# A change to a kernel

A Trainium2 kernel in raw Bass. Each change is traced through the code before it is run; then its result is given, and at the end why.

## The inputs

From the reference program:

~~~python
kernel_name = 'mk_gnn_ffn_d1_gnn_r64_27c195'
_drawn_inputs = setup_inputs
def setup_inputs(seed: int=0):
    np.random.seed(seed)
    _w = jnp.asarray
    def _rec_inputs():
        import jax
        import jax.numpy as jnp
        _gk = jax.random.key(seed)
        x = -0.0003713 + 1 * jax.random.normal(jax.random.fold_in(_gk, 1), (50000, 256), jnp.float32)
        src = jax.random.randint(jax.random.fold_in(_gk, 2), (25000,), 0, 50000, jnp.int32)
        dst = jax.random.randint(jax.random.fold_in(_gk, 3), (25000,), 0, 50000, jnp.int32)
        _o = jnp.argsort(dst, stable=True)
        src = src[_o]
        dst = dst[_o]
        edge_weight = 0.00107675 + 0.999702 * jax.random.normal(jax.random.fold_in(_gk, 12), (25000,), jnp.float32)
        return (x, src, dst, edge_weight)
    x, src, dst, edge_weight = _rec_inputs()
    def _L0_gnn_setup():
        import jax, jax.numpy as jnp
        import numpy as np
        N = 50000
        NNZ = 12500
        D = 256
        key = jax.random.key(seed)
        k1, k2, k3, k4 = jax.random.split(key, 4)
        m = jax.random.normal(k1, (N, D), dtype=jnp.float32)
        row = jnp.sort(jax.random.randint(k2, (NNZ,), 0, N))
        col = jax.random.randint(k3, (NNZ,), 0, N)
        vals = jax.random.normal(k4, (NNZ,), dtype=jnp.float32)
        return {'m': m, 'row': row, 'col': col, 'vals': vals}
    _L0_gnn_all = _L0_gnn_setup()
    _L0_gnn_in = {k: v for k, v in _L0_gnn_all.items() if k in ()}
    del _L0_gnn_all
    def _L0_ffn_setup():
        import math
        import jax, jax.numpy as jnp
        import numpy as np
        CAPACITY_FACTOR = 1.25
        key = jax.random.key(seed)
        ks = jax.random.split(key, 5)
        B, L, D, F, E = (8, 128, 256, 1024, 8)
        h = jax.random.normal(ks[0], (B, L, D), dtype=jnp.float32)
        gate_w = jax.random.normal(ks[1], (D, E), dtype=jnp.float32) * 0.02
        gate_b = jnp.zeros((E,), dtype=jnp.float32)
        w1 = jax.random.normal(ks[2], (E, D, F), dtype=jnp.float32) * (1.0 / math.sqrt(D))
        b1 = jnp.zeros((E, F), dtype=jnp.float32)
        w2 = jax.random.normal(ks[3], (E, F, D), dtype=jnp.float32) * (1.0 / math.sqrt(F))
        b2 = jnp.zeros((E, D), dtype=jnp.float32)
        return {'h': h, 'gate_w': gate_w, 'gate_b': gate_b, 'w1': w1, 'b1': b1, 'w2': w2, 'b2': b2}
    _L0_ffn_all = _L0_ffn_setup()
    _L0_ffn_in = {k: v for k, v in _L0_ffn_all.items() if k in ('gate_w', 'gate_b', 'w1', 'b1', 'w2', 'b2')}
    del _L0_ffn_all
    return {'x': x, 'src': src, 'dst': dst, 'edge_weight': edge_weight, 'L0_ffn_gate_w': _L0_ffn_in['gate_w'], 'L0_ffn_gate_b': _L0_ffn_in['gate_b'], 'L0_ffn_w1': _L0_ffn_in['w1'], 'L0_ffn_b1': _L0_ffn_in['b1'], 'L0_ffn_w2': _L0_ffn_in['w2'], 'L0_ffn_b2': _L0_ffn_in['b2']}
def setup_inputs(seed=0):
    import zlib
    import numpy as np
    out = dict(_drawn_inputs(seed))
    spreads = {'L0_ffn_gate_b': (0.0, 0.1), 'L0_ffn_b1': (0.0, 0.742), 'L0_ffn_b2': (0.0, 0.524)}
    factors = {}
    for name, (base, spread) in spreads.items():
        noise = np.random.default_rng([zlib.crc32(name.encode()), seed]).standard_normal(out[name].shape)
        drawn = base * np.exp(spread * noise) if base else spread * noise
        out[name] = jnp.asarray(drawn.astype(out[name].dtype))
    for name, factor in factors.items():
        out[name] = (out[name] * factor).astype(out[name].dtype)
    return out
~~~

## The kernel

This version passes the check below. Parts that the changes do not touch are left out, as marked.

~~~python
import math
from contextlib import ExitStack
import concourse.bass as bass
from concourse import mybir
ALU = mybir.AluOpType
ACT = mybir.ActivationFunctionType
AX = mybir.AxisListType
F32 = mybir.dt.float32
F32R = mybir.dt.float32r
F16 = mybir.dt.float16
I32 = mybir.dt.int32
U8 = mybir.dt.uint8
P = 128
G = 8
STEP = G * P
# ... lines 16 to 22 stand in the diff
        self.base, self.n = base, 0
    def inc(self):
        self.n += 1
        return 1
    def now(self):
        return self.base + self.n
HOLD = 6
INPUTS = 3
# ... lines 31 to 38 left out
def edge_and_constants(nc, ctx, t):
    x, src, dst, weight = t["x"], t["src"], t["dst"], t["weight"]
    agg = t["agg"]
    N, D = x.shape
# ... lines 43 to 49 left out
    def sb(name, shape, dt):
        return ctx.enter_context(nc.sbuf_tensor(name, shape, dt))
    def sem(name):
        return ctx.enter_context(nc.semaphore(name))
# ... lines 54 to 64 left out
    stats = sb("e_stats", [P, G, 6], F32)
    mv = sb("e_mv", [P, 2, G, 2], F32)
    std = sb("e_std", [P, 2, G], F32)
# ... lines 68 to 74 left out
    shift = sb("shift", [P, G], F32)
    target = sb("target", [P, HOLD, G], I32)
    ones, before, ident, eps = t["ones"], t["before"], t["ident"], t["eps"]
    ps_sum = ctx.enter_context(nc.psum_tensor("ps_sum", [P, G, D], F32))
    ps_cnt = ctx.enter_context(nc.psum_tensor("ps_cnt", [P, 512], F32))
    weights_loaded = sem("weights_loaded")
    set_up = sem("set_up")
    pool_set = sem("pool_set")
    agg_zeroed = sem("agg_zeroed")
    idx_loaded = [sem(f"idx_loaded{r}") for r in range(INPUTS)]
    gathered = [sem(f"gathered{r}") for r in range(INPUTS)]
# ... lines 86 to 96 left out
    step = sem("e_step")
# ... lines 98 to 105 left out
    with nc.Block() as block:
        @block.sync
        def _(sp):
            def load(i, r):
                s, h = HOLD * i + r, r % INPUTS
                if not (isinstance(i, int) and s < INPUTS):
                    sp.wait_ge(edge_done, s + 1 - INPUTS)
                b = base_of(i, r)
                sp.dma_start(dst_col[:, h, :], row_view(dst[bass.ds(b, STEP)])).then_inc(idx_loaded[h], 16)
                sp.dma_start(src_col[:, h, :], row_view(src[bass.ds(b, STEP)])).then_inc(idx_loaded[h], 16)
                sp.dma_start(w_col[:, h, :], row_view(weight[bass.ds(b, STEP)])).then_inc(idx_loaded[h], 16)
                sp.dma_start(src_row[:, h, :], src[bass.ds(b, STEP)].partition_broadcast(P))\
                    .then_inc(idx_loaded[h], 16)
            steps(sp, S, HOLD, load)
            w1, w2, raw = t["w1"], t["w2"], t["raw"]
            WF = raw.shape[1] // 2
# ... lines 122 to 127 left out
        def _(pool):
# ... lines 129 to 132 left out
            pool.affine_select(out=before[:], in_=before[:], compare_op=ALU.is_gt, fill=0.0, base=0,
                               pattern=[[1, P]], channel_multiplier=-1).then_inc(pool_set, 1)
            pool.affine_select(out=ident[:], in_=ident[:], compare_op=ALU.not_equal, fill=1.0, base=0,
                               pattern=[[-1, P]], channel_multiplier=1).then_inc(pool_set, 1)
            def gather(i, r):
                s, h = HOLD * i + r, r % INPUTS
                pool.wait_ge(idx_loaded[h], 64 * (turn(i, r) + 1))
                pool.nop(nofuse=True)
                if not (isinstance(i, int) and s < INPUTS):
                    pool.wait_ge(edge_done, s + 1 - INPUTS)
                    pool.nop(nofuse=True)
                for c in range(G):
                    pool.indirect_dma_start(
                        out=rows[:, h, c, :], out_offset=None, in_=x[:, :],
                        in_offset=bass.IndirectOffsetOnAxis(ap=dst_col[:, h, c:c + 1], axis=0),
                    ).then_inc(gathered[h], 16)
# ... lines 149 to 218 left out
        def _(v):
# ... lines 220 to 226 left out
            def masks(h, q, chunks):
                for c in chunks:
                    last = v.tensor_scalar(same[:, h, c, :], src_row[:, q, :], srcf[:, h, c:c + 1], None,
                                           ALU.is_equal)
                return last
            def body(i, r):
# ... lines 233 to 238 left out
                for c in range(G):
                    last = v.bn_stats(stats[:, c, :], rows[:, q, c, :])
# ... lines 241 to 243 left out
                for c in range(G):
                    last = v.bn_aggr(mv[:, h, c, :], stats[:, c, :])
# ... lines 246 to 264 left out
                for c in range(G):
                    last = v.tensor_tensor(earlier[:, h, c, :],
# ... lines 267 to 270 left out
                for c in range(G):
                    last = v.tensor_scalar(msg[:, h, c, :], norm16[:, h, c, :], w32[:, h, c:c + 1], None, ALU.mult)
# ... lines 273 to 283 left out
        def _(pe):
            def body(i, r):
# ... lines 286 to 290 left out
                for c in range(G):
                    for b in range(c):
                        pe.matmul(ps_cnt[:, c:c + 1], seen(b, c), ones[:, 0:1], start=(b == 0), stop=False)
                    last = pe.matmul(ps_cnt[:, c:c + 1], earlier[:, h, c, :], ones[:, 0:1],
# ... lines 295 to 297 left out
                for k in range(BANKS):
                    if not (isinstance(i, int) and s == 0):
                        pe.wait_ge(sums_out, BANKS * (s - 1) + k + 1)
                    for c in range(k * PER_BANK, (k + 1) * PER_BANK):
                        for b in range(G):
                            last = pe.matmul(ps_sum[:, c, :], seen(b, c), msg[:, h, b, :],
# ... lines 304 to 306 left out
def route_tokens(nc, ctx, t):
    x, agg, slots, out = t["x"], t["agg"], t["slots"], t["out"]
    gate_w, gate_b = t["gate_w"], t["gate_b"]
    N, D = x.shape
    E = gate_w.shape[1]
    KD = D // P
    W = slots.shape[1]
    C, QUEUE = t["C"], t["QUEUE"]
    S = -(-N // STEP)
    LAST = S - 1
    REPEATED = S * STEP - N
    assert LAST % RING == 0
    def base_of(i, r):
        s = RING * i + r
        return N - STEP if (isinstance(i, int) and s == LAST) else i * (RING * STEP) + r * STEP
    def sb(name, shape, dt):
        return ctx.enter_context(nc.sbuf_tensor(name, shape, dt))
    def sem(name):
# ... lines 325 to 331 stand in the diff
    gb = sb("gb", [P, E], F32)
    stats = sb("t_stats", [P, G, 6], F32)
    mv = sb("t_mv", [P, 2, G, 2], F32)
    std = sb("t_std", [P, 2, G], F32)
    shift = sb("t_shift", [P, 2, G], F32)
    token_i = sb("token_i", [P, G], I32)
    token = sb("token", [P, G], F32)
    expert_i = sb("expert_i", [P, E], I32)
    expert = sb("expert", [P, E], F32)
# ... lines 341 to 346 stand in the diff
    best = sb("best", [P, G], F32)
    hot = sb("hot", [P, 2, G, E], F16)
    place = sb("place", [P, 2, G + 1, E], F32)
    kept_hot = sb("kept_hot", [P, G, E], F32)
    own = sb("own", [P, G, E], F32)
    kept = sb("kept", [P, G], F32)
    where = sb("where", [P, G], F32)
    slot_i = sb("slot_i", [P, RING, G], I32)
    ones, before, ident, eps = t["ones"], t["before"], t["ident"], t["eps"]
    ps_T = ctx.enter_context(nc.psum_tensor("ps_T", [P, G * KD, P], F32))
    ps_L = ctx.enter_context(nc.psum_tensor("ps_L", [P, 512], F32))
    ps_R = ctx.enter_context(nc.psum_tensor("ps_R", [P, 512], F32))
    logits = ps_L[:, 0:G * E].rearrange("p (g e) -> p g e", g=G)
    ranks = ps_R[:, 0:(G + 1) * E].rearrange("p (g e) -> p g e", g=G + 1)
    bound_i = sb("bound_i", [1, E, t["UMAX"]], I32)
# ... lines 362 to 367 left out
    first_unit, first_row, first_blank = t["first_unit"], t["first_row"], t["first_blank"]
    consts = sem("t_consts")
    split = sem("t_split")
    pool_set = sem("t_pool_set")
    loaded = [sem(f"t_loaded{r}") for r in range(2)]
    x1_ready = sem("x1_ready")
# ... lines 374 to 385 left out
    step = sem("t_step")
# ... lines 387 to 389 left out
    with nc.Block() as block:
        @block.sync
        def _(sp):
            sp.dma_start(gw[:], gate_w.rearrange("(k p) e -> p k e", p=P)).then_inc(consts, 16)
            sp.dma_start(gb[:], gate_b.partition_broadcast(P)).then_inc(consts, 16)
            def load(i, r):
                s = RING * i + r
# ... lines 397 to 409 stand in the diff
                load(0, r)
                store(0, r - 1, base_of(0, r - 1))
            with sp.Fori(1, S // RING) as i:
                for r in range(RING):
                    load(i, r)
# ... lines 415 to 419 left out
            load(n, 0)
            store(n - 1, RING - 1, base_of(n - 1, RING - 1))
            sp.wait_ge(out_written[RING - 1], 16 * n)
            store(n, 0, base_of(n, 0))
            for r in range(RING):
# ... lines 425 to 445 stand in the diff
                pool.wait_ge(sent[r], 16 * G * (S // RING + (r < S % RING)))
        @block.scalar
        def _(act):
            def body(i, r):
# ... lines 450 to 452 left out
                act.activation(std[:, q, :], mv[:, q, :, 1], ACT.Sqrt, bias=eps[:, 0:1]).then_inc(std_ready, 1)
                act.wait_ge(norm_ready, s + 1)
                if not (isinstance(i, int) and s < 2):
                    act.wait_ge(turned, BANKS * (s - 1))
                act.nop(nofuse=True)
                def copy(k):
                    if k == 0 and not (isinstance(i, int) and s < 1):
                        act.wait_ge(gated, s)
                    act.wait_ge(turned, BANKS * s + k + 1)
                    part = slice(k * PER_BANK, (k + 1) * PER_BANK)
# ... lines 463 to 470 stand in the diff
                copy(BANKS - 1)
            steps(act, S, RING, body)
        @block.tensor
        def _(pe):
            def rank(i, r):
                s = RING * i + r
                q = r % 2
# ... lines 478 to 487 stand in the diff
                pe.wait_ge(hT_ready, BANKS * s + k + 1)
                if not (isinstance(i, int) and isinstance(s, int) and s < 1):
                    pe.wait_ge(hot_ready, s)
                else:
                    pe.wait_ge(consts, 32)
                for g in range(k * G // BANKS, (k + 1) * G // BANKS):
                    for kd in range(KD):
                        last = pe.matmul(logits[:, g, :], hT[:, g * KD + kd, :], gw[:, kd, :],
                                         start=(kd == 0), stop=(kd == KD - 1))
                if k == BANKS - 1:
                    last.then_inc(gated, 1)
            def body(i, r):
                s = RING * i + r
                q = r % 2
                for k in range(BANKS):
                    pe.wait_ge(h_ready, BANKS * s + k + 1)
                    if not (isinstance(i, int) and s < 1):
                        pe.wait_ge(hT_ready, BANKS * (s - 1) + k + 1)
                    for n in range(k * PER_BANK, (k + 1) * PER_BANK):
                        g, kd = divmod(n, KD)
                        last = pe.transpose(ps_T[:, n, :], h[:, q, g, kd * P:(kd + 1) * P], ident[:])
                    last.then_inc(turned, 1)
                    if k == 1 and not (isinstance(i, int) and s < 1):
                        rank(*((i, r - 1) if r else (i - 1, RING - 1)))
                    if k:
                        gate(s, k - 1, i)
                gate(s, BANKS - 1, i)
            steps(pe, S, RING, body)
# ... lines 516 to 526 stand in the diff
            v.tensor_scalar(prefer[:], expert[:], -1.0, float(E), ALU.mult, ALU.add)
            v.tensor_scalar(limit[:], expert[:], float(QUEUE), float(C), ALU.mult, ALU.add)
            v.tensor_scalar(place[:, 1, G, :], expert[:], float(QUEUE), None, ALU.mult).then_inc(step, 1)
            v.wait_ge(step, 2)
# ... lines 531 to 534 left out
            def statistics(i, r, n):
                s = RING * i + r
                q = r % 2
                last_step = isinstance(i, int) and s == LAST
                v.wait_ge(loaded[q], 32 * ((RING // 2) * i + r // 2 + 1))
# ... lines 540 to 551 stand in the diff
                else:
                    v.engine_nop().then_inc(step, n.inc())
                v.wait_ge(step, n.now())
                v.nop(nofuse=True)
                for g in range(G):
                    last = v.bn_aggr(mv[:, q, g, :], stats[:, g, :])
                last.then_inc(stats_ready, 1)
# ... lines 559 to 573 stand in the diff
                s = RING * i + r
                q = r % 2
                last_step = isinstance(i, int) and s == LAST
                v.wait_ge(gated, s + 1)
                v.tensor_tensor(lg[:], logits, gb[:].unsqueeze(1).broadcast_to([P, G, E]), ALU.add)\
                    .then_inc(step_b, n.inc())
# ... lines 580 to 586 stand in the diff
                v.scalar_tensor_tensor(out=cand[:], in0=less, scalar=0.0,
                                       in1=prefer[:].unsqueeze(1).broadcast_to([P, G, E]),
                                       op0=ALU.is_equal, op1=ALU.mult).then_inc(step_b, n.inc())
                v.wait_ge(step_b, n.now())
                v.tensor_reduce(best[:], cand[:], AX.X, ALU.max).then_inc(step_b, n.inc())
                v.wait_ge(step_b, n.now())
                if last_step:
                    v.tensor_tensor(own[:], cand[:], best[:].unsqueeze(2).broadcast_to([P, G, E]), ALU.is_equal)\
                        .then_inc(step_b, n.inc())
                    v.wait_ge(step_b, n.now())
                    v.tensor_tensor(hot[:, q], own[:], fresh[:].unsqueeze(2).broadcast_to([P, G, E]), ALU.mult)\
                        .then_inc(hot_ready, 1)
                else:
                    v.tensor_tensor(hot[:, q], cand[:], best[:].unsqueeze(2).broadcast_to([P, G, E]), ALU.is_equal)\
                        .then_inc(hot_ready, 1)
                    v.engine_nop().then_inc(step_b, n.inc())
            def slot(i, r, n):
# ... lines 604 to 614 left out
                v.tensor_tensor(kept_hot[:], kept_hot[:], hot[:, q], ALU.mult).then_inc(step_b, n.inc())
                v.tensor_reduce(where[:], own[:], AX.X, ALU.add).then_inc(step_b, n.inc())
                v.wait_ge(step_b, n.now())
                v.tensor_reduce(kept[:], kept_hot[:], AX.X, ALU.add).then_inc(step_b, n.inc())
                v.wait_ge(step_b, n.now())
                v.scalar_tensor_tensor(out=where[:], in0=kept[:], scalar=-FLAG, in1=where[:],
                                       op0=ALU.mult, op1=ALU.add).then_inc(step_b, n.inc())
                v.wait_ge(step_b, n.now())
                v.tensor_scalar(slot_i[:, r, :], where[:], FLAG, None, ALU.add).then_inc(slot_ready, 1)
                assert n.n == PER_B - CHOICE, n.n
            def body(i, r):
# ... lines 626 to 628 left out
                scales(i, r, a)
                if not (isinstance(i, int) and s == 0):
                    choice(*steps_before(i, r, 1), Count((s - 1) * PER_B))
            steps(v, S, RING, body)
            n = LAST // RING
# ... lines 634 to 639 stand in the diff
            v.wait_ge(step, n.now())
            v.scalar_tensor_tensor(out=queued[:], in0=expert[0:1, :], scalar=-float(QUEUE), in1=filled[:],
                                   op0=ALU.mult, op1=ALU.add).then_inc(step, n.inc())
            v.wait_ge(step, n.now())
            v.tensor_tensor(over[:], queued[:].unsqueeze(2).broadcast_to([1, E, t["UMAX"]]), bound_i[:], ALU.is_gt)\
                .then_inc(step, n.inc())
            v.wait_ge(step, n.now())
            v.tensor_reduce(count[:], over[:], AX.X, ALU.add).then_inc(step, n.inc())
            v.memset(begin[:], 0.0).then_inc(step, n.inc())
            v.wait_ge(step, n.now())
            for e in range(E):
                v.scalar_tensor_tensor(out=begin[:, e + 1:e + 2], in0=count[:, e:e + 1], scalar=1.0,
                                       in1=begin[:, e:e + 1], op0=ALU.max, op1=ALU.add).then_inc(step, n.inc())
                v.wait_ge(step, n.now())
            v.tensor_scalar(offset[:], expert[0:1, :], float(QUEUE), None, ALU.mult).then_inc(step, n.inc())
            v.wait_ge(step, n.now())
            v.scalar_tensor_tensor(out=offset[:], in0=begin[:, 0:E], scalar=-float(t["UNIT"]), in1=offset[:],
                                   op0=ALU.mult, op1=ALU.add).then_inc(step, n.inc())
            v.wait_ge(step, n.now())
# ... lines 659 to 664 stand in the diff
    first_unit, first_row, first_blank = t["first_unit"], t["first_row"], t["first_blank"]
    E, D, F = w1.shape
    N = out.shape[0]
    W = slots.shape[1]
    QUEUE, UNIT, UMAX = t["QUEUE"], t["UNIT"], t["UMAX"]
    KD, KF = D // P, F // P
    SUB = UNIT // P
    WF = KD * F
    assert KF * D == WF and E >= 6 and E % 2 == 0
    HUGE = 1e4
    def sb(name, shape, dt):
        return ctx.enter_context(nc.sbuf_tensor(name, shape, dt))
    def sem(name):
        return ctx.enter_context(nc.semaphore(name))
    raw, whi, wlo = t["raw"], t["whi"], t["wlo"]
    b1r = sb("b1r", [E * KF, P], F32)
    b1c = sb("b1c", [P, E * KF], F32)
# ... lines 682 to 690 stand in the diff
    xlo = sb("xlo", [P, KD, UNIT], F32R)
    hm = sb("hm", [P, KF, UNIT], F32)
    hhi = sb("hhi", [P, KF, UNIT], F32R)
    hlo = sb("hlo", [P, KF, UNIT], F32R)
    ex = sb("ex", [P, SUB, E], F32)
    total = sb("total", [P, SUB], F32)
    prob = sb("prob", [P, SUB], F32)
    y = sb("y", [P, SUB, D], F32)
    low = sb("low", [P, SUB, D], F32)
    finite = sb("finite", [P, SUB, D], U8)
    yo = sb("yo", [P, SUB, D], F32)
    ident = t["ident"]
    ps_T = ctx.enter_context(nc.psum_tensor("u_T", [P, KD, UNIT], F32))
    ps_H = ctx.enter_context(nc.psum_tensor("u_H", [P, 2, UNIT], F32))
    ps_Y = ctx.enter_context(nc.psum_tensor("u_Y", [P, SUB, 512], F32))
    b1_loaded = sem("b1_loaded")
# ... lines 707 to 719 stand in the diff
    ex_ready = sem("ex_ready")
    prob_ready = sem("prob_ready")
    turned = sem("u_turned")
# ... lines 723 to 725 left out
    relu_done = sem("relu_done")
    hhi_ready = sem("hhi_ready")
    hid_ready = sem("hid_ready")
# ... lines 729 to 737 stand in the diff
    def experts(eng, body):
        def one(e, buf):
            begin = eng.value_load(first_unit[0:1, bass.ds(e, 1)], min_val=0, max_val=(E - 1) * UMAX)
            end = eng.value_load(first_unit[0:1, bass.ds(e + 1, 1)], min_val=1, max_val=E * UMAX)
# ... lines 742 to 748 left out
    with nc.Block() as block:
        @block.sync
        def _(sp):
# ... lines 752 to 764 stand in the diff
                if not (isinstance(e, int) and e == E - 1):
# ... lines 766 to 784 stand in the diff
                pool.dma_start(raw[:, 0:WF].rearrange("p (k f) -> p k f", k=KD),
                               w1[bass.ds(e, 1)].rearrange("o (k p) f -> (o p) k f", p=P)).then_inc(raw_loaded, 16)
                pool.dma_start(raw[:, WF:2 * WF].rearrange("p (k d) -> p k d", k=KF),
                               w2[bass.ds(e, 1)].rearrange("o (k p) d -> (o p) k d", p=P)).then_inc(raw_loaded, 16)
            def split_weights(e, buf):
                pool.wait_ge(raw_loaded, 32 * e)
                pool.nop(nofuse=True)
                pool.tensor_copy(whi[:, buf, :], raw[:]).then_inc(split, 1)
                pool.wait_ge(split, 2 * e + 1)
                pool.tensor_tensor(wlo[:, buf, :], raw[:], whi[:, buf, :].bitcast(F32), ALU.subtract)\
# ... lines 795 to 802 stand in the diff
                    split_weights(e + 1, 1 - buf)
                if not (isinstance(e, int) and e >= E - 2):
                    pool.wait_ge(split, 2 * (e + 2))
# ... lines 806 to 811 stand in the diff
                        pool.indirect_dma_start(
                            out=out[:, :], out_offset=bass.IndirectOffsetOnAxis(ap=token[:, s:s + 1], axis=0),
                            in_=yo[:, s, :], in_offset=None, bounds_check=N - 1, oob_is_err=False,
                        ).then_inc(y_sent, 16)
                    pool.wait_ge(y_sent, 16 * SUB * (u + 1))
# ... lines 817 to 825 stand in the diff
            def expert(e, buf, begin, end):
                act.activation(b1e[:], b1c[:, bass.ds(e * KF, KF)], ACT.Copy).then_inc(b1_own, 1)
# ... lines 828 to 837 stand in the diff
                        act.activation(hm[:, f, :], ps_H[:, f % 2, :], ACT.Relu, bias=b1e[:, f:f + 1])\
                            .then_inc(relu_done, 1)
                        act.wait_ge(relu_done, KF * u + (f + 1 + SEED["relu_done"]))
# ... lines 841 to 846 stand in the diff
        def _(v):
            v.memset(blank[:], 0.0).then_inc(blank_set, 1)
# ... lines 849 to 868 stand in the diff
                v.tensor_tensor(xlo[:], ps_T[:], xhi[:].bitcast(F32), ALU.subtract).then_inc(x_ready, 1)
            def expert(e, buf, begin, end):
                v.tensor_copy(b2e[:], b2b[:, bass.ds(e, 1), :].rearrange("p o d -> p (o d)")).then_inc(b2_own, 1)
                v.wait_ge(b2_own, e + 1)
                v.nop(nofuse=True)
                with v.Fori(begin, end) as u:
                    c = Count(u * PER)
                    normalise(u + 1)
                    for f in range(KF):
                        v.wait_ge(hhi_ready, KF * u + (f + 1))
                        v.tensor_tensor(hlo[:, f, :], hm[:, f, :], hhi[:, f, :].bitcast(F32), ALU.subtract)\
                            .then_inc(hid_ready, 1)
                    v.wait_ge(ex_ready, u + 1)
                    v.tensor_reduce(total[:], ex[:], AX.X, ALU.add).then_inc(step, c.inc())
                    lower(u + 1)
                    v.wait_ge(step, c.now())
                    v.reciprocal(prob[:], total[:]).then_inc(prob_ready, 1)
                    v.wait_ge(second_done, u + 1)
                    for s in range(SUB):
                        last = v.tensor_tensor(y[:, s, :], ps_Y[:, s, 0:D], b2e[:], ALU.add)
                    last.then_inc(y_read, 1)
                    v.wait_ge(prob_ready, u + 1 + SEED["prob_ready"])
                    v.wait_ge(y_read, u + 1 + SEED["y_read"])
                    for s in range(SUB):
                        last = v.tensor_scalar(y[:, s, :], y[:, s, :], prob[:, s:s + 1], None, ALU.mult)
                    last.then_inc(step, c.inc())
                    v.wait_ge(step, c.now())
# ... lines 896 to 902 stand in the diff
                    v.wait_ge(step, c.now())
# ... lines 904 to 910 stand in the diff
            v.wait_ge(b2_loaded, 16)
            experts(v, expert)
        @block.tensor
        def _(pe):
            pe.wait_ge(b1_loaded, 16)
# ... lines 916 to 922 stand in the diff
                    for k in range(KD):
                        last = pe.transpose(ps_T[:, k, s * P:(s + 1) * P], hn[:, s, k * P:(k + 1) * P], ident[:])
                last.then_inc(turned, 1)
            transposes(0)
            def expert(e, buf, begin, end):
                pe.wait_ge(split, 2 * (e + 1))
                pe.nop(nofuse=True)
                with pe.Fori(begin, end) as u:
                    pe.wait_ge(x_ready, u + 1)
                    for f in range(KF):
                        pe.wait_ge(relu_done, KF * u + (f - 1 + SEED["relu_done"]))
                        passes = [(w, a, k) for k in range(KD) for w, a in ((whi, xhi), (whi, xlo), (wlo, xhi))]
                        for j, (w, a, k) in enumerate(passes):
                            last = pe.matmul(ps_H[:, f % 2, :], w1_at(w, buf, k, f), a[:, k, :],
                                             start=(j == 0), stop=(j == len(passes) - 1))
                        last.then_inc(first_done, 1)
                    transposes(u + 1)
                    pe.wait_ge(y_read, u + SEED["y_read"])
                    for f in range(KF):
                        pe.wait_ge(hid_ready, KF * u + (f + 1 + SEED["hid_ready"]))
                        for s in range(SUB):
                            cols = slice(s * P, (s + 1) * P)
                            for j, (a, w) in enumerate(((hhi, whi), (hhi, wlo), (hlo, whi))):
                                last = pe.matmul(ps_Y[:, s, 0:D], a[:, f, cols], w2_at(w, buf, f),
                                                 start=(f == 0 and j == 0), stop=(f == KF - 1 and j == 2))
                    last.then_inc(second_done, 1)
            experts(pe, expert)
def build_program(nc, x, src, dst, edge_weight, gate_w, gate_b, w1, b1, w2, b2, out):
    N, D = x.shape
    E = gate_w.shape[1]
    C = max(1, math.ceil(CAPACITY_FACTOR * N / E))
    UNIT = 4 * P
    UMAX = -(-C // UNIT)
    QUEUE = (UMAX + 1) * UNIT
    W = LOGIT + E
    AGG = -(-(N + STEP) // (16 * P)) * (16 * P)
    t = dict(x=x, src=src, dst=dst, weight=edge_weight, gate_w=gate_w, gate_b=gate_b, w1=w1, b1=b1,
             w2=w2, b2=b2, out=out, C=C, QUEUE=QUEUE, UNIT=UNIT, UMAX=UMAX)
    t["agg"] = nc.dram_tensor("agg", (AGG, D), F16, kind="Internal").ap()
    t["slots"] = nc.dram_tensor("slots", (E * QUEUE, W), F32, kind="Internal").ap()
    with ExitStack() as outer:
        t["ident"] = outer.enter_context(nc.sbuf_tensor("ident", [P, P], F32))
        t["before"] = outer.enter_context(nc.sbuf_tensor("before", [P, P], F16))
        t["ones"] = outer.enter_context(nc.sbuf_tensor("ones", [P, P], F16))
        t["eps"] = outer.enter_context(nc.sbuf_tensor("eps", [P, 1], F32))
        for name, n in (("first_unit", E + 1), ("first_row", E), ("first_blank", E)):
            t[name] = outer.enter_context(nc.sbuf_tensor(name, [1, n], I32))
        WF = w1.shape[1] * w1.shape[2] // P
        t["raw"] = outer.enter_context(nc.sbuf_tensor("raw", [P, 2 * WF], F32))
        with ExitStack() as ctx:
            edge_and_constants(nc, ctx, t)
        t["whi"] = outer.enter_context(nc.sbuf_tensor("whi", [P, 2, 2 * WF], F32R))
        t["wlo"] = outer.enter_context(nc.sbuf_tensor("wlo", [P, 2, 2 * WF], F32R))
# ... lines 976 to 995 left out
~~~

## The check

Each version is built for the chip and then run in the instruction-level simulator with its race detector on. The run must end, and the outputs must be finite and agree with the reference within bounds. A version can fail by a data race, a semaphore race, a deadlock, NaN or inf, wrong values, a read of memory that it has not written, or a refusal by the build. The simulator fills memory that was never written with NaN and refuses most reads of bytes that still belong to an earlier tile.

## Change 1, to the kernel above

~~~diff
--- before.py
+++ after.py
@@ -16,7 +16,7 @@
 EPS = 1e-5
 CAPACITY_FACTOR = 1.25
 FLAG = float(1 << 20)
-MEAN, RSTD, TOKEN, LOGIT = 256, 257, 258, 259
+MEAN, RSTD, TOKEN, LOGIT = 0, 1, 2, 3
 RING = 4
 class Count:
     def __init__(self, base):
@@ -325,7 +325,8 @@
         return ctx.enter_context(nc.semaphore(name))
     xt = sb("xt", [P, 2, G, D], F32)
     at = sb("at", [P, 2, G, D], F16)
-    pay = sb("pay", [P, RING, G, W], F32)
+    x1 = sb("x1", [P, RING, G, D], F32)
+    rec = sb("rec", [P, RING, G, W], F32)
     h = sb("h", [P, 2, G, D], F32)
     hT = sb("hT", [P, G * KD, P], F32)
     gw = sb("gw", [P, KD, E], F32)
@@ -341,6 +342,7 @@
     prefer = sb("prefer", [P, E], F32)
     limit = sb("limit", [P, E], F32)
     fresh = sb("fresh", [P, G], F16)
+    upto = sb("upto", [P, P], F16)
     lg = sb("lg", [P, G, E], F32)
     cand = sb("cand", [P, G, E], F32)
     top = sb("top", [P, G], F32)
@@ -397,13 +399,13 @@
                 if not (isinstance(i, int) and s < 2):
                     sp.wait_ge(x1_ready, s - 1)
                 b = base_of(i, r)
-                sp.dma_start(xt[:, r % 2], x[bass.ds(b, STEP), :].rearrange("(g p) d -> p g d", p=P))\
+                sp.dma_start(xt[:, r % 2], x[bass.ds(b, STEP), :].rearrange("(p g) d -> p g d", g=G))\
                     .then_inc(loaded[r % 2], 16)
-                sp.dma_start(at[:, r % 2], agg[bass.ds(b, STEP), :].rearrange("(g p) d -> p g d", p=P))\
+                sp.dma_start(at[:, r % 2], agg[bass.ds(b, STEP), :].rearrange("(p g) d -> p g d", g=G))\
                     .then_inc(loaded[r % 2], 16)
             def store(i, r, b):
                 sp.wait_ge(x1_ready, RING * i + r + 1)
-                sp.dma_start(out[bass.ds(b, STEP), :].rearrange("(g p) d -> p g d", p=P), pay[:, r, :, 0:D])\
+                sp.dma_start(out[bass.ds(b, STEP), :].rearrange("(p g) d -> p g d", g=G), x1[:, r])\
                     .then_inc(out_written[r], 16)
             load(0, 0)
             for r in range(1, RING):
@@ -425,21 +427,24 @@
                 sp.wait_ge(out_written[r], 16 * (n + (r == 0)))
         @block.gpsimd
         def _(pool):
-            pool.iota(token_i[:], [[P, G]], base=0, channel_multiplier=1).then_inc(pool_set, 1)
+            pool.iota(token_i[:], [[1, G]], base=0, channel_multiplier=G).then_inc(pool_set, 1)
             pool.iota(expert_i[:], [[1, E]], base=0, channel_multiplier=0).then_inc(pool_set, 1)
             pool.iota(bound_i[:], [[0, E], [t["UNIT"], t["UMAX"]]], base=0, channel_multiplier=0)\
                 .then_inc(pool_set, 1)
             pool.memset(fresh[:], 1.0).then_inc(pool_set, 1)
-            pool.wait_ge(pool_set, 4)
+            pool.memset(upto[:], 1.0).then_inc(pool_set, 1)
+            pool.wait_ge(pool_set, 5)
             pool.affine_select(out=fresh[:], in_=fresh[:], compare_op=ALU.is_ge, fill=0.0, base=-REPEATED,
-                               pattern=[[P, G]], channel_multiplier=1).then_inc(pool_set, 1)
+                               pattern=[[1, G]], channel_multiplier=G).then_inc(pool_set, 1)
+            pool.affine_select(out=upto[:], in_=upto[:], compare_op=ALU.is_ge, fill=0.0, base=0,
+                               pattern=[[1, P]], channel_multiplier=-1).then_inc(pool_set, 1)
             def body(i, r):
                 pool.wait_ge(slot_ready, RING * i + r + 1)
                 pool.nop(nofuse=True)
                 for g in range(G):
                     pool.indirect_dma_start(
                         out=slots[:, :], out_offset=bass.IndirectOffsetOnAxis(ap=slot_i[:, r, g:g + 1], axis=0),
-                        in_=pay[:, r, g, :], in_offset=None, bounds_check=E * QUEUE - 1, oob_is_err=False,
+                        in_=rec[:, r, g, :], in_offset=None, bounds_check=E * QUEUE - 1, oob_is_err=False,
                     ).then_inc(sent[r], 16)
             steps(pool, S, RING, body)
             for r in range(RING):
@@ -463,8 +468,8 @@
                     act.activation(hT[:, part, :], ps_T[:, part, :], ACT.Copy).then_inc(hT_ready, 1)
                 for k in range(BANKS):
                     for g in range(k * G // BANKS, (k + 1) * G // BANKS):
-                        last = act.activation(h[:, q, g, :], pay[:, r, g, 0:D], ACT.Identity,
-                                              bias=shift[:, q, g:g + 1], scale=pay[:, r, g, RSTD:RSTD + 1])
+                        last = act.activation(h[:, q, g, :], x1[:, r, g, :], ACT.Identity,
+                                              bias=shift[:, q, g:g + 1], scale=rec[:, r, g, RSTD:RSTD + 1])
                     last.then_inc(h_ready, 1)
                     if k:
                         copy(k - 1)
@@ -478,10 +483,15 @@
                 pe.wait_ge(hot_ready, s + 1)
                 if not (isinstance(i, int) and s < 1):
                     pe.wait_ge(slot_ready, s)
-                pe.matmul(ranks[:, 0:G, :], before[:], hot[:, q], start=True, stop=False, skip_group_check=True)
                 for g in range(G):
-                    last = pe.matmul(ranks[:, g + 1:G + 1, :], ones[:],
-                                     hot[:, q, g, :].unsqueeze(1).broadcast_to([P, G - g, E]),
+                    pe.matmul(ranks[:, 0:g + 1, :], before[:], hot[:, q, g, :].unsqueeze(1).broadcast_to([P, g + 1, E]),
+                              start=(g == 0), stop=False, skip_group_check=True)
+                for g in range(G - 1):
+                    pe.matmul(ranks[:, g + 1:G, :], upto[:],
+                              hot[:, q, g, :].unsqueeze(1).broadcast_to([P, G - 1 - g, E]),
+                              start=False, stop=False, skip_group_check=True)
+                for g in range(G):
+                    last = pe.matmul(ranks[:, G, :], ones[:], hot[:, q, g, :],
                                      start=False, stop=(g == G - 1), skip_group_check=True)
                 last.then_inc(ranked, 1)
             def gate(s, k, i):
@@ -516,11 +526,7 @@
             rank(LAST // RING, 0)
         @block.vector
         def _(v):
-            v.wait_ge(pool_set, 5)
-            raw, whi, wlo = t["raw"], t["whi"], t["wlo"]
-            v.tensor_copy(whi[:, 0, :], raw[:]).then_inc(split, 1)
-            v.wait_ge(split, 1)
-            v.tensor_tensor(wlo[:, 0, :], raw[:], whi[:, 0, :].bitcast(F32), ALU.subtract)
+            v.wait_ge(pool_set, 7)
             v.tensor_copy(token[:], token_i[:])
             v.tensor_copy(expert[:], expert_i[:]).then_inc(step, 1)
             v.wait_ge(step, 1)
@@ -540,12 +546,12 @@
                 if not (isinstance(i, int) and i == 0):
                     v.wait_ge(sent[r], 16 * G * i)
                     v.wait_ge(out_written[r], 16 * i)
-                v.tensor_tensor(pay[:, r, :, 0:D], xt[:, q], at[:, q], ALU.add).then_inc(x1_ready, 1)
+                v.tensor_tensor(x1[:, r], xt[:, q], at[:, q], ALU.add).then_inc(x1_ready, 1)
                 if not (isinstance(i, int) and s < 2):
                     slot(*steps_before(i, r, 2), Count((s - 2) * PER_B + CHOICE))
                 v.wait_ge(x1_ready, s + 1)
                 for g in range(G):
-                    last = v.bn_stats(stats[:, g, :], pay[:, r, g, 0:D])
+                    last = v.bn_stats(stats[:, g, :], x1[:, r, g, :])
                 last.then_inc(step, n.inc())
                 if last_step:
                     v.tensor_scalar(token[:], token[:], -float(REPEATED), None, ALU.add).then_inc(step, n.inc())
@@ -559,15 +565,15 @@
             def scales(i, r, n):
                 s = RING * i + r
                 q = r % 2
-                v.tensor_copy(pay[:, r, :, TOKEN].bitcast(I32), token[:]).then_inc(step, n.inc())
+                v.tensor_copy(rec[:, r, :, TOKEN].bitcast(I32), token[:]).then_inc(step, n.inc())
                 v.wait_ge(step, n.now())
                 v.tensor_scalar(token[:], token[:], float(STEP), None, ALU.add)
-                v.tensor_copy(pay[:, r, :, MEAN], mv[:, q, :, 0])
+                v.tensor_copy(rec[:, r, :, MEAN], mv[:, q, :, 0])
                 v.wait_ge(std_ready, s + 1)
-                v.reciprocal(pay[:, r, :, RSTD], std[:, q, :]).then_inc(step, n.inc())
+                v.reciprocal(rec[:, r, :, RSTD], std[:, q, :]).then_inc(step, n.inc())
                 v.wait_ge(step, n.now())
                 v.scalar_tensor_tensor(out=shift[:, q, :], in0=mv[:, q, :, 0], scalar=-1.0,
-                                       in1=pay[:, r, :, RSTD], op0=ALU.mult, op1=ALU.mult)\
+                                       in1=rec[:, r, :, RSTD], op0=ALU.mult, op1=ALU.mult)\
                     .then_inc(norm_ready, 1)
                 assert n.n == PER_A, n.n
             def choice(i, r, n):
@@ -580,7 +586,7 @@
                 v.wait_ge(step_b, n.now())
                 v.tensor_reduce(top[:], lg[:], AX.X, ALU.max).then_inc(step_b, n.inc())
                 v.wait_ge(step_b, n.now())
-                less = pay[:, r, :, LOGIT:LOGIT + E]
+                less = rec[:, r, :, LOGIT:LOGIT + E]
                 v.tensor_tensor(less, lg[:], top[:].unsqueeze(2).broadcast_to([P, G, E]), ALU.subtract)\
                     .then_inc(step_b, n.inc())
                 v.wait_ge(step_b, n.now())
@@ -634,6 +640,8 @@
             slot(*steps_before(n, 0, 1), Count((LAST - 1) * PER_B + CHOICE))
             choice(n, 0, Count(LAST * PER_B))
             slot(n, 0, Count(LAST * PER_B + CHOICE))
+            raw, whi, wlo = t["raw"], t["whi"], t["wlo"]
+            v.tensor_copy(whi[:, 0, :], raw[:]).then_inc(split, 1)
             n = Count(S * PER_A + SET)
             v.wait_ge(slot_ready, S)
             v.tensor_tensor(filled[:], place[0:1, LAST % 2, G, :], limit[0:1, :], ALU.min).then_inc(step, n.inc())
@@ -659,6 +667,8 @@
             v.tensor_copy(first_unit[:], begin[:])
             v.tensor_copy(first_row[:], offset[:])
             v.tensor_copy(first_blank[:], filled[:]).then_inc(step, n.inc())
+            v.wait_ge(split, 1)
+            v.tensor_tensor(wlo[:, 0, :], raw[:], whi[:, 0, :].bitcast(F32), ALU.subtract)
 def run_experts(nc, ctx, t):
     slots, out = t["slots"], t["out"]
     w1, b1, w2, b2 = t["w1"], t["b1"], t["w2"], t["b2"]
@@ -682,9 +692,11 @@
     b1e = sb("b1e", [P, KF], F32)
     b2b = sb("b2b", [P, E, D], F32)
     b2e = sb("b2e", [P, D], F32)
-    pay = sb("u_pay", [P, RING, SUB, W], F32)
+    rec = sb("u_rec", [P, SUB, W], F32)
+    own = sb("own_rec", [P, 2, SUB, W], F32)
+    x1 = sb("u_x1", [P, SUB, D], F32)
+    keep = sb("keep", [P, 2, SUB, D], F32)
     blank = sb("blank", [P, SUB, W], F32)
-    scales = sb("scales", [P, SUB, 2], F32)
     token = sb("u_token", [P, SUB], I32)
     hn = sb("hn", [P, SUB, D], F32)
     xhi = sb("xhi", [P, KD, UNIT], F32R)
@@ -707,13 +719,15 @@
     b2_loaded = sem("b2_loaded")
     blank_set = sem("blank_set")
     blanked = sem("blanked")
+    x1_clear = sem("x1_clear")
     b1_turned = sem("b1_turned")
     b1_ready = sem("b1_ready")
     b1_own = sem("b1_own")
     b2_own = sem("b2_own")
     raw_loaded = sem("raw_loaded")
     split = sem("split")
-    pay_loaded = sem("pay_loaded")
+    rec_loaded = sem("rec_loaded")
+    gathered = sem("u_gathered")
     y_sent = sem("y_sent")
     y_clear = sem("y_clear")
     hn_ready = sem("hn_ready")
@@ -729,9 +743,10 @@
     second_done = sem("second_done")
     y_read = sem("y_read")
     y_ready = sem("y_ready")
-    scales_ready = sem("scales_ready")
+    kept = sem("u_kept")
     step = sem("u_step")
-    SEED = dict(y_clear=1, prob_ready=1, relu_done=2, hid_ready=KF, y_read=1, y_ready=RING,
+    LEAD = 2
+    SEED = dict(y_clear=1, hn_ready=1, kept=1, prob_ready=1, relu_done=2, hid_ready=KF, y_read=1, y_ready=RING,
                 split=2)
     w1_at = lambda w, b, k, f: w[:, b, k * F + f * P:k * F + (f + 1) * P]
     w2_at = lambda w, b, f: w[:, b, WF + f * D:WF + (f + 1) * D]
@@ -752,13 +767,13 @@
             sp.dma_start(b1r[:], b1.rearrange("e (k p) -> (e k) p", p=P)).then_inc(b1_loaded, 16)
             def blank_behind(e):
                 row = sp.value_load(first_blank[0:1, bass.ds(e, 1)], min_val=0, max_val=E * QUEUE - UNIT)
-                sp.dma_start(slots[bass.ds(row, UNIT), :].rearrange("(s p) w -> p s w", p=P), blank[:])\
+                sp.dma_start(slots[bass.ds(row, UNIT), :].rearrange("(p s) w -> p s w", s=SUB), blank[:])\
                     .then_inc(blanked, 16)
             sp.wait_ge(blank_set, 2)
             blank_behind(0)
             def load(u, row):
-                sp.dma_start(pay[:, u % RING, :, :], slots[bass.ds(row, UNIT), :].rearrange("(s p) w -> p s w", p=P))\
-                    .then_inc(pay_loaded, 16)
+                sp.dma_start(rec[:], slots[bass.ds(row, UNIT), :].rearrange("(p s) w -> p s w", s=SUB))\
+                    .then_inc(rec_loaded, 16)
             def expert(e, buf, begin, end):
                 sp.wait_ge(blanked, 16 * (e + 1))
                 sp.nop(nofuse=True)
@@ -766,19 +781,20 @@
                     blank_behind(e + 1)
                 at = sp.value_load(first_row[0:1, bass.ds(e, 1)], min_val=0, max_val=E * QUEUE - UNIT)
                 with sp.Fori(begin, end) as u:
-                    sp.wait_ge(y_ready, u + (1 - RING + SEED["y_ready"]))
+                    sp.wait_ge(hn_ready, u + SEED["hn_ready"])
                     sp.nop(nofuse=True)
                     load(u, (u * UNIT + at).with_bounds(min_val=0, max_val=E * QUEUE - UNIT))
-                    sp.wait_ge(pay_loaded, 16 * (u + 1))
+                    sp.wait_ge(rec_loaded, 16 * (u + 1))
                     sp.nop(nofuse=True)
             sp.dma_start(b2b[:], b2.partition_broadcast(P)).then_inc(b2_loaded, 16)
             experts(sp, expert)
             units = sp.value_load(first_unit[0:1, E:E + 1], min_val=E, max_val=E * UMAX)
-            sp.wait_ge(y_ready, units + (1 - RING + SEED["y_ready"]))
-            sp.nop(nofuse=True)
-            load(units, 0)
-            sp.wait_ge(pay_loaded, 16 * (units + 1))
-            sp.nop(nofuse=True)
+            for extra in range(LEAD):
+                sp.wait_ge(hn_ready, units + (extra + SEED["hn_ready"]))
+                sp.nop(nofuse=True)
+                load(units + extra, 0)
+                sp.wait_ge(rec_loaded, 16 * (units + (extra + 1)))
+                sp.nop(nofuse=True)
         @block.gpsimd
         def _(pool):
             def load_weights(e):
@@ -795,8 +811,21 @@
                     .then_inc(split, 1)
             pool.sem_inc(y_clear, SEED["y_clear"])
             pool.sem_inc(split, SEED["split"])
-            pool.wait_ge(pay_loaded, 16)
-            pool.nop(nofuse=True)
+            pool.memset(x1[:], 0.0).then_inc(x1_clear, 1)
+            pool.wait_ge(x1_clear, 1)
+            def gather(u):
+                pool.wait_ge(rec_loaded, 16 * (u + 1))
+                pool.nop(nofuse=True)
+                pool.wait_ge(kept, u + SEED["kept"])
+                pool.nop(nofuse=True)
+                for s in range(SUB):
+                    pool.indirect_dma_start(
+                        out=x1[:, s, :], out_offset=None, in_=out[:, :],
+                        in_offset=bass.IndirectOffsetOnAxis(ap=rec[:, s, TOKEN:TOKEN + 1].bitcast(I32), axis=0),
+                        bounds_check=N - 1, oob_is_err=False,
+                    ).then_inc(gathered, 16)
+            gather(0)
+            gather(1)
             load_weights(1)
             def expert(e, buf, begin, end):
                 if not (isinstance(e, int) and e == E - 1):
@@ -806,6 +835,7 @@
                     pool.nop(nofuse=True)
                     load_weights(e + 2)
                 with pool.Fori(begin, end) as u:
+                    gather(u + LEAD)
                     pool.wait_ge(y_ready, u + 1 + SEED["y_ready"])
                     pool.nop(nofuse=True)
                     for s in range(SUB):
@@ -817,9 +847,19 @@
                     pool.nop(nofuse=True)
                     pool.sem_inc(y_clear, 1)
             experts(pool, expert)
+            units = pool.value_load(first_unit[0:1, E:E + 1], min_val=E, max_val=E * UMAX)
+            pool.wait_ge(gathered, 16 * SUB * (units + LEAD))
+            pool.nop(nofuse=True)
         @block.scalar
         def _(act):
             act.sem_inc(relu_done, SEED["relu_done"])
+            act.sem_inc(kept, SEED["kept"])
+            def hold(u):
+                act.wait_ge(gathered, 16 * SUB * (u + 1))
+                if not isinstance(u, int):
+                    act.wait_ge(y_ready, u - 1 + SEED["y_ready"])
+                    act.nop(nofuse=True)
+                act.activation(keep[:, u % 2], x1[:], ACT.Copy).then_inc(kept, 1)
             def upper(u):
                 act.wait_ge(turned, u + 1)
                 act.activation(xhi[:], ps_T[:], ACT.Copy).then_inc(xhi_ready, 1)
@@ -828,10 +868,11 @@
                 act.wait_ge(b1_own, e + 1)
                 act.nop(nofuse=True)
                 with act.Fori(begin, end) as u:
-                    act.wait_ge(hn_ready, u + 1)
+                    act.wait_ge(hn_ready, u + 1 + SEED["hn_ready"])
                     act.wait_ge(prob_ready, u + SEED["prob_ready"])
                     act.nop(nofuse=True)
-                    act.activation(ex[:], pay[:, u % RING, :, LOGIT:LOGIT + E], ACT.Exp).then_inc(ex_ready, 1)
+                    act.activation(ex[:], own[:, u % 2, :, LOGIT:LOGIT + E], ACT.Exp).then_inc(ex_ready, 1)
+                    hold(u + 1)
                     for f in range(KF):
                         act.wait_ge(first_done, KF * u + (f + 1))
                         act.wait_ge(hid_ready, KF * u + (f + 1 - KF + SEED["hid_ready"]))
@@ -841,6 +882,7 @@
                         act.activation(hhi[:, f, :], hm[:, f, :], ACT.Copy).then_inc(hhi_ready, 1)
                     upper(u + 1)
             act.wait_ge(b1_ready, 1)
+            hold(0)
             upper(0)
             experts(act, expert)
         @block.vector
@@ -849,20 +891,19 @@
             v.wait_ge(blank_set, 1)
             v.memset(blank[:, :, TOKEN:TOKEN + 1].bitcast(I32), 1 << 20).then_inc(blank_set, 1)
             for name, s in (("hid_ready", hid_ready), ("prob_ready", prob_ready), ("y_read", y_read),
-                            ("y_ready", y_ready)):
+                            ("y_ready", y_ready), ("hn_ready", hn_ready)):
                 v.sem_inc(s, SEED[name])
             v.wait_ge(b1_turned, 1)
             v.tensor_copy(b1c[:], ps_T[:, 0, 0:E * KF]).then_inc(b1_ready, 1)
             PER = 6
             def normalise(u):
-                v.wait_ge(pay_loaded, 16 * (u + 1))
-                v.tensor_copy(scales[:], pay[:, u % RING, :, MEAN:RSTD + 1]).then_inc(scales_ready, 1)
-                v.wait_ge(scales_ready, u + 1)
+                v.wait_ge(gathered, 16 * SUB * (u + 1))
+                v.tensor_copy(own[:, u % 2], rec[:])
                 if not isinstance(u, int):
                     v.wait_ge(turned, u)
                 for s in range(SUB):
-                    last = v.tensor_scalar(hn[:, s, :], pay[:, u % RING, s, 0:D], scales[:, s, 0:1],
-                                           scales[:, s, 1:2], ALU.subtract, ALU.mult)
+                    last = v.tensor_scalar(hn[:, s, :], x1[:, s, :], rec[:, s, MEAN:MEAN + 1],
+                                           rec[:, s, RSTD:RSTD + 1], ALU.subtract, ALU.mult)
                 last.then_inc(hn_ready, 1)
             def lower(u):
                 v.wait_ge(xhi_ready, u + 1)
@@ -896,7 +937,7 @@
                     v.tensor_scalar(finite[:], y[:], 0.0, 0.0, ALU.mult, ALU.is_equal)
                     v.tensor_scalar(low[:], y[:], 0.0, -HUGE, ALU.is_lt, ALU.mult).then_inc(step, c.inc())
                     v.wait_ge(y_clear, u + SEED["y_clear"])
-                    v.tensor_copy(token[:], pay[:, u % RING, :, TOKEN].bitcast(I32))
+                    v.tensor_copy(token[:], own[:, u % 2, :, TOKEN].bitcast(I32))
                     v.tensor_scalar(yo[:], y[:], 0.0, HUGE, ALU.is_gt, ALU.mult).then_inc(step, c.inc())
                     v.wait_ge(step, c.now())
                     v.tensor_tensor(yo[:], yo[:], low[:], ALU.add).then_inc(step, c.inc())
@@ -904,7 +945,7 @@
                     v.nop(nofuse=True)
                     v.copy_predicated(yo[:], finite[:], y[:]).then_inc(step, c.inc())
                     v.wait_ge(step, c.now())
-                    v.tensor_tensor(yo[:], yo[:], pay[:, u % RING, :, 0:D], ALU.add).then_inc(y_ready, 1)
+                    v.tensor_tensor(yo[:], yo[:], keep[:, u % 2], ALU.add).then_inc(y_ready, 1)
                     assert c.n == PER, c.n
             normalise(0)
             lower(0)
@@ -916,7 +957,7 @@
             pe.transpose(ps_T[:, 0, 0:E * KF], b1r[:], ident[0:E * KF, 0:E * KF]).then_inc(b1_turned, 1)
             pe.wait_ge(b1_ready, 1)
             def transposes(u):
-                pe.wait_ge(hn_ready, u + 1)
+                pe.wait_ge(hn_ready, u + 1 + SEED["hn_ready"])
                 if not isinstance(u, int):
                     pe.wait_ge(x_ready, u)
                 for s in range(SUB):
~~~

### Trace

1. Hunks in order.
 - Record fields MEAN, RSTD, TOKEN, LOGIT become 0 to 3, so W = LOGIT + E = 11.
 - Route: `pay` splits into `x1` and `rec`; `upto` is new; loads and stores move to "(p g)".
 - Pool: iota and select patterns follow that layout; `pool_set` reaches 7.
 - ACT reads `x1` and `rec`; the rank matmuls are rebuilt in `ps_R`.
 - The first weight split moves to the end of Vector's route stream.
 - Experts: `rec`, `own`, `x1`, `keep` replace `pay` and `scales`; semaphores `x1_clear`, `rec_loaded`, `u_gathered`, `u_kept` are new; `hn_ready` gains seed 1; LEAD = 2.

2. Space. Route: `pay` was 4·8·267·4 = 34176 bytes; `x1` 32768 + `rec` 1408 = 34176, and `upto` adds 256. Experts: 17088 + 32 + a blank of 4272 becomes 176 + 352 + 4096 + 8192 + 176. Space shrinks there.

3. Token layout. Row b + 8p + g sits at (p, g) for x, agg and out. `iota` with [[1, G]], multiplier G gives 8p + g. S = 49, LAST = 48, REPEATED = 176; `fresh` keeps 8p + g ≥ 176, exactly the rows not already seen. Five increments come before `wait_ge(pool_set, 5)`, then two selects; Vector waits for 7. PE reads `upto` only after `hot_ready`, which Vector raises after that wait.

4. Are ranks still in token order? Token (p, g') must count (p2, g2) with p2 < p, or p2 = p and g2 < g'. For chunk g, `before` adds strict p2 < p to columns 0..g, that is g' ≤ g; `upto` (j − p ≥ 0, so p2 ≤ p) adds to g+1..7. Both clauses hold. Column G receives `ones` for all eight chunks: the step total, as before.

5. Does the single start work? The first matmul writes column group 0 with start; the Trainium skill's PSUM page says this clears the bits over the whole bank in its quadrants. Chunk 1 then accumulates on group 0 and overwrites group 1, and so on up to group 7. Group G's first write meets a clear bit and overwrites. `ps_R` is its own bank-sized tensor, and `slot_ready` ≥ s orders the previous Vector read. The broadcast goes to [P, 1, E] at g = 0 and has 64 columns at g = 7: legal.

6. Record buffers in route. `x1[r]` rewrites wait for `sent[r]` and `out_written[r]` as `pay` did; `rec[r]` is written later on Vector. The scatter reads all 11 columns: three from `scales`, eight through `less`, all before `slot_ready`. The number of `step` increments is unchanged.

7. Moved split. `whi` is written, `split` reaches 1, and `wlo` follows `wait_ge(split, 1)`. It carries no increment and is the last Vector instruction. Does anything order PE's later read? `first_unit` and `first_row` are also written without increments and are read by other engines' `value_load` in the next block, so that hand-over rests on the block's end; its code is not printed. `raw` is overwritten only in the next block, first by `load_weights(1)`.

8. `rec` in experts. load(u) waits `hn_ready` ≥ u + 1, meaning normalise(0..u−1) ended. load(0): 1 from `sem_inc`. load(1): 2, after normalise(0). normalise(u−1) itself waited for gathered 64·u, so the gather no longer reads its offsets; the copy to `own` precedes the incrementing instruction on Vector, whose queue is strict FIFO. `rec` is free.

9. `x1`. gather(u) waits rec_loaded 16(u+1), implying normalise(u−1) done, and `kept` ≥ u + 1, meaning hold(0..u−1) done. Both readers are covered. Four DMAs add 64; gather(u+1) cannot begin before normalise(u), so no foreign increments meet the wait. Pool's memset fills `x1` first and `x1_clear` is waited for, so rows skipped for token 1<<20 hold zeros or older finite data; blank RSTD = 0 makes hn zero.

10. `own[u%2]`. ACT reads it after `hn_ready` ≥ u + 2. normalise(u+2) in body u+1 follows Vector's `ex_ready` ≥ u + 1 and Vector's own token copy. Token bits copied as fp32 are subnormals: are they flushed? The skill's scalar-operand page describes fp32 ADD as exact through subnormals, which suggests preservation; a plain fp32 copy should keep them.

11. `keep`. hold(u+1) waits y_ready ≥ u + 4, with seed 4: units 0..u−1 finished, the last user being u−1 with the same parity. Vector's read at unit u follows hhi of unit u, later on ACT than hold(u); hold(0) precedes `upper(0)`.

12. Deadlock, first trip: gather(0) needs load(0) and kept 1. normalise(0) gives hn_ready 2, hold(0) gives kept 2, load(1) and gather(1) follow. Body u: normalise(u+1) and hold(u+1) use gather(u+1), issued in Pool iteration u−1 before its scatter. Pool's gather(u+2) needs normalise(u+1) and hold(u+1), both early in body u and not dependent on scatter(u). hold(u+1) needs y of u−1, whose ACT inputs were issued in body u−1. No cycle. An expert of one unit moves load(1) to the next expert, where blanked 32 is already issued.

13. Last trip: SP loads units and units + 1 from row 0, after hn_ready units + 1 and units + 2; the last body supplies normalise(units). Pool iteration units−1 issues gather(units+1) after hold(units). The final gathered wait is 64(units + 2), exactly the total.

14. DRAM `out`. gather(u+2) may be in flight beside scatter(u); no semaphore separates them. Do rows overlap? Each fresh token has at most one slot; units u and u+2 hold different tokens. The two extras reread unit 0, whose scatter ended long before under `wait_ge(y_sent, ...)`, since units ≥ 8. Blank tokens are skipped. Byte overlap is absent; only a detector treating indirect accesses as the whole tensor would object, yet the route code already has several unordered scatters into `slots`.

15. Slot rows in "(p s)" order agree for blank, load and token; tile s stays consistent through transposes, ps_Y and scatter.

16. Weighing: no fault found on any printed schedule. The riskiest new access is the gather from `out` into the single `x1`; `pool.wait_ge(kept, u + SEED["kept"])` with the `rec_loaded` wait closes the buffer reuse, and unique tokens close the DRAM side. A pass is forecast, the remaining doubt being step 14's detector.

Verdict before the run: it passes the check (chance of passing: 85 in 100).

### Result

The version passed the check. It also gave the right result on a Trainium2 chip.

## Why change 1 passed

A near version read memory that it had not written, or went out of bounds:

~~~text
RuntimeError: Attempt to read data for sbuf tensor rec (id: 42) accessed memory that's potentially conflicting with
  - sums (line 51, 
~~~

From that version to this one:

~~~diff
--- before.py
+++ after.py
@@ -996,5 +996,5 @@
     UMAX = -(-C // UNIT)
     QUEUE = (UMAX + 1) * UNIT
-    W = LOGIT + E + 1
+    W = LOGIT + E
     AGG = -(-(N + STEP) // (16 * P)) * (16 * P)
     t = dict(x=x, src=src, dst=dst, weight=edge_weight, gate_w=gate_w, gate_b=gate_b, w1=w1, b1=b1,
~~~

The place most easily broken is the width of the scattered record. The route block sends `in_=rec[:, r, g, :]`, all W columns, so every one of them must be written before `slot_ready`. With `W = LOGIT + E` and LOGIT = 3, W is 11. `scales` writes columns TOKEN, MEAN and RSTD (2, 0, 1), and `choice` writes the other eight through `less = rec[:, r, :, LOGIT:LOGIT + E]`. No column is left over.

The near version had `W = LOGIT + E + 1`, which is 12. Nothing printed writes column 11 of `rec`, yet the scatter reads it. The message says a read of sbuf tensor `rec` touched memory "potentially conflicting with" `sums`. A name with the prefix-free form `rec` is the route block's tensor, since the expert block's is `u_rec`. `sums` is an edge-stage tensor: the message's line 51 is the `return` of the helper `sb` in `edge_and_constants`, whose `ExitStack` has closed. Its bytes lay under the never-written column; the call that names it is left out and the message is cut.

The rule comes from the check's statement: most reads of bytes that still belong to an earlier tile are refused. The line that meets it is `W = LOGIT + E`.

The trace in hindsight. The forecast was right. Step 6 decided it: "The scatter reads all 11 columns: three from `scales`, eight through `less`, all before `slot_ready`". That count is exactly what the near version broke. Step 16 put the greatest risk elsewhere, in the gather into the single `x1`. The simulator run settles step 14's doubt about its detector and the gather from `out` beside the scatter. Step 7 rested on block-end code not printed, and step 10 on a guess that an fp32 copy keeps subnormal token bits; the chip's right result agrees with both on the inputs run, without proving either in general.

To carry over. When a packed record is split or its fields renumbered, recount its width against the columns each writer fills, because a transfer of the whole row reads any column left over.
